# A change to a kernel

A Trainium2 kernel in Tile. Each change is traced through the code before it is run; then its result is given, and at the end why.

## The inputs

From the reference program:

~~~python
kernel_name = 'mk_prb_d1_jaxref_r8_c0c512'
~~~

The reference program's inputs, by name, type and shape:

~~~text
L0_attn_hidden_states: float32 [2, 512, 512]
L0_attn_qkv_w: float32 [12288, 512]
L0_attn_out_w: float32 [512, 4096]
L0_attn_gate_w: float32 [4096, 512]
L0_attn_norm_w: float32 [4096]
L0_ffn_W_base: float32 [512, 512]
L0_ffn_b_base: float32 [512]
L0_ffn_W_router: float32 [8, 512]
L0_ffn_A: float32 [8, 16, 512]
L0_ffn_B: float32 [8, 512, 16]
~~~

## The kernel

This version passes the check below.

~~~python
from collections import defaultdict
from contextlib import ExitStack
import numpy as np
import concourse.bass as bass
import concourse.tile as tile
from concourse import mybir
from concourse._compat import with_exitstack
from concourse.masks import make_identity
F32 = mybir.dt.float32
AF = mybir.ActivationFunctionType
ALU = mybir.AluOpType
AX = mybir.AxisListType
PSUM = bass.MemoryType.PSUM
DRAM = bass.MemoryType.DRAM
P = 128
B, S, HID = 2, 512, 512
H, D = 32, 128
KC = HID // P
TB = S // P
NT = B * TB
HG = 4
NG = H // HG
NP = H // 2
NE, R = 8, 16
ER = NE * R
SCALING = 32 / R
EPS = 1e-5
LOWEST = -3.0e38
SLOPE = (1 / 2 ** (8 / H)) ** (np.arange(H) + 1.0) * (1.0 - 1 / (32 - 1 + 1e-5) + 1e-5)
BLOCK_DECAY = [float(x) for x in np.exp(-SLOPE * P).astype(np.float32)]
@with_exitstack
def attn_moe_kernel(ctx: ExitStack, tc: tile.TileContext, x, qk_w, v_w, gate_w, out_w, norm_w,
                    decay, base_w, base_b, router_a_w, lora_b, out):
    nc = tc.nc
    dram = ctx.enter_context(tc.tile_pool(name="dram", bufs=1, space=DRAM))
    keep = ctx.enter_context(tc.tile_pool(name="keep", bufs=1))
    ps = ctx.enter_context(tc.tile_pool(name="ps", bufs=1, space=PSUM))
    attention = ctx.enter_context(ExitStack())
    work = attention.enter_context(tc.tile_pool(name="work", bufs=1))
    projections = ctx.enter_context(ExitStack())
    def right(name):
        return projections.enter_context(tc.tile_pool(name=name, bufs=1, side="right"))
    seeded = [ps.tile([P, 512], F32, tag=f"sd{i}", name=f"sd{i}") for i in range(3)]
    banks = {"fr": 2, "sc": 2, "at": 1}
    def bank(tag):
        return ps.tile([P, 512], F32, tag=tag, name=f"ps_{tag}", bufs=banks[tag])
    RING = {"qk": (2, 5), "v": (1, 5), "gate": (1, 3), "scores": (1, 3), "gT": (1, 2), "sq": (1, 1)}
    def ring(tag, shape=None):
        n, bufs = RING[tag]
        return work.tile(shape or [P, n * 512], F32, tag=tag, name=tag, bufs=bufs)
    def mm(o, lhsT, rhs, start, stop):
        nc.tensor.matmul(o, lhsT, rhs, start=start, stop=stop)
    ssq = [keep.tile([P, S], F32, tag=f"ssq{b}", name=f"ssq{b}") for b in range(B)]
    ident = keep.tile([P, P], F32, tag="ident", name="ident")
    ones = keep.tile([P, 1], F32, tag="ones", name="ones")
    nw = keep.tile([P, H], F32, tag="nw", name="nw")
    g_kept = [dram.tile([P, 2, 2, B, S // 2], F32, tag=f"g_kept{p}", name=f"g_kept{p}") for p in range(NP)]
    v_kept, gate_kept = ([dram.tile([P, 2, HG, B, S], F32, tag=f"{n}_kept{i}", name=f"{n}_kept{i}")
                          for i in range(NG // 2)] for n in ("v", "gate"))
    x_kept, x_base = (dram.tile([P, NT, HID], F32, tag=n, name=n) for n in ("x_kept", "x_base"))
    routed = dram.tile([P, NT, NE + ER], F32, tag="routed", name="routed")
    def inv_sqrt(sp, mean_sq, n, name, scale=None):
        a = sp.tile([P, n], F32, tag=f"{name}a", name=f"{name}a")
        y = sp.tile([P, n], F32, tag=f"{name}y", name=f"{name}y")
        z = sp.tile([P, n], F32, tag=f"{name}z", name=f"{name}z")
        if scale is None:
            nc.vector.tensor_scalar_add(a, mean_sq, EPS)
        else:
            nc.vector.tensor_scalar(a, mean_sq, scale, EPS, ALU.mult, ALU.add)
        nc.scalar.activation(z, a, AF.Sqrt)
        nc.vector.reciprocal(y, z)
        nc.vector.tensor_tensor(z, y, y, ALU.mult)
        nc.vector.tensor_tensor(z, z, a, ALU.mult)
        nc.vector.tensor_scalar(z, z, -0.5, 1.5, ALU.mult, ALU.add)
        nc.vector.tensor_tensor(y, y, z, ALU.mult)
        return y
    xs = right("xs")
    aw = right("aw")
    VG = 2 * (NG // 2)
    NSET = VG + NG
    blocks, sums2, operand = {}, {}, {}
    def kind(n):
        return 2 if n >= VG else n % 2
    def load_block(n, fo, ko):
        t = blocks[n, fo, ko] = aw.tile([P, 2, 2, 256], F32, tag="raw", name="raw", bufs=5)
        ks = slice(2 * ko, 2 * ko + 2)
        for i in range(2):
            if kind(n) == 0:
                nc.sync.dma_start(t[:, i], v_w[n - n % 2 + i][:, ks, fo * 256 : (fo + 1) * 256])
            elif kind(n) == 1:
                h = 4 * (n - n % 2) + 4 * i + 2 * fo
                nc.sync.dma_start(t[:, i], gate_w[h : h + 2, :, ks, :].rearrange("f p k d -> p f (k d)"))
            else:
                nc.sync.dma_start(t[:, :, i, :],
                                  qk_w[4 * (n - VG) + 2 * fo + i][:, :, ks, :].rearrange("p u k d -> p u (k d)"))
    def inner(n, block, fi, ki):
        x_, y_ = (ki, fi) if kind(n) == 0 else (fi, ki)
        return block[:, :, x_, y_ * P : (y_ + 1) * P]
    def encode(n, q):
        def outer(k, a, b, op):
            t = sums2[n, k] = aw.tile([P, 2, 2, 256], F32, tag="s", name="s", bufs=3)
            nc.gpsimd.tensor_tensor(t, a, b, op)
        b = {(i, j): blocks.get((n, i, j)) for i in range(2) for j in range(2)}
        if q == 6:
            outer(1, b[1, 0], b[1, 1], ALU.add)
            yield
            outer(2, sums2[n, 1], b[0, 0], ALU.subtract)
            yield
        elif q == 7:
            outer(3, b[0, 0], b[1, 0], ALU.subtract)
        elif q == 3:
            t = sums2[n, 4] = sums2[n, 2]
            nc.gpsimd.tensor_tensor(t, b[0, 1], t, ALU.subtract)
        for _ in range(1 if q == 6 else 3):
            yield
        block = {1: b[0, 0], 2: b[0, 1], 3: sums2.get((n, 4)), 4: b[1, 1], 5: sums2.get((n, 1)),
                 6: sums2.get((n, 2)), 7: sums2.get((n, 3))}[q]
        a11, a12, a21, a22 = (inner(n, block, i, j) for i in range(2) for j in range(2))
        e = aw.tile([P, 4, 2, P], F32, tag="e", name="e", bufs=3)
        nc.gpsimd.tensor_tensor(e[:, 0], a21, a22, ALU.add)
        yield
        nc.gpsimd.tensor_tensor(e[:, 1], e[:, 0], a11, ALU.subtract)
        yield
        nc.gpsimd.tensor_tensor(e[:, 2], a11, a21, ALU.subtract)
        yield
        nc.gpsimd.tensor_tensor(e[:, 3], a12, e[:, 1], ALU.subtract)
        operand[n, q] = {1: a11, 2: a12, 3: e[:, 3], 4: a22, 5: e[:, 0], 6: e[:, 1], 7: e[:, 2]}
    rounds = []
    for n in range(NSET):
        start = {0: [(0, 1), (1, 1), (0, 6)], 1: [(0, 4), (1, 6)]}.get(n, [(n, 1), (n - 1, 4), (n, 6)])
        rounds += start + [(n, q) for q in (2, 5, 7, 3)]
    rounds.append((NSET - 1, 4))
    xnT = xs.tile([P, KC, S], F32, tag="xnT", name="xnT")
    b22 = xs.tile([P, 2, S], F32, tag="b22", name="b22")
    xsum = [xs.tile([P, 2, S], F32, tag=f"xsum{i}", name=f"xsum{i}") for i in range(4)]
    xt = [xs.tile([P, 4, S // 2], F32, tag=f"xt{q}", name=f"xt{q}") for q in range(1, 8)]
    b11, b21 = xnT[:, 0:2], xnT[:, 2:4]
    b12 = ring("qk", [P, 2, S])
    with tc.tile_pool(name="setup", bufs=1, side="right") as sp:
        x_sb = [sp.tile([P, HID], F32, tag=f"x{t}", name=f"x{t}") for t in range(NT)]
        make_identity(nc, ident)
        nc.gpsimd.memset(ones, 1.0)
        wra = sp.tile([P, KC, NE + ER], F32, tag="wra", name="wra")
        wbase = sp.tile([P, KC, HID], F32, tag="wbase", name="wbase")
        for t in range(NT):
            nc.sync.dma_start(x_sb[t], x[t * P : (t + 1) * P, :])
            if t == 2:
                nc.sync.dma_start(wra, router_a_w)
        load_block(0, 0, 0)
        nc.sync.dma_start(wbase, base_w)
        for fo, ko in ((1, 0), (1, 1), (0, 1)):
            load_block(0, fo, ko)
        load_block(1, 0, 0)
        nc.sync.dma_start(nw, norm_w)
        for i in range(2):
            for _ in encode(*rounds[i]):
                pass
        nc.gpsimd.tensor_scalar(nw, nw, 0.5, None, ALU.mult)
        def tokens(t, c):
            b, tt = divmod(t, TB)
            of = slice(tt * P, (tt + 1) * P)
            return xnT[:, c, of] if b == 0 else b12[:, c, of] if c < 2 else b22[:, c - 2, of]
        ra_sb = sp.tile([P, NT, NE + ER], F32, tag="ra_sb", name="ra_sb")
        stats = sp.tile([P, NT, 6], F32, tag="stats", name="stats")
        mv = sp.tile([P, NT, 2], F32, tag="mv", name="mv")
        for g, ts in enumerate(((0,), (1, 2), (3, 4, 5), (6, 7))):
            for t in ts:
                nc.vector.bn_stats(stats[:, t, :], x_sb[t])
                nc.vector.bn_aggr(mv[:, t, :], stats[:, t, :])
            rstd = inv_sqrt(sp, mv[:, ts[0] : ts[-1] + 1, 1], len(ts), f"ln{g}")
            for i, t in enumerate(ts):
                b, tt = divmod(t, TB)
                of = slice(tt * P, (tt + 1) * P)
                xn = ring("gate")
                nc.vector.tensor_scalar(xn, x_sb[t], mv[:, t, 0:1], rstd[:, i : i + 1],
                                        ALU.subtract, ALU.mult)
                tp = bank("fr")
                for c in range(KC):
                    nc.tensor.transpose(tp[:, c * P : (c + 1) * P], xn[:, c * P : (c + 1) * P], ident)
                tp = tp.rearrange("p (c s) -> p c s", c=KC)
                if b == 0:
                    nc.scalar.copy(xnT[:, :, of], tp)
                else:
                    nc.scalar.copy(b12[:, :, of], tp[:, 0:2])
                    nc.scalar.copy(b22[:, :, of], tp[:, 2:4])
                ra = bank("sc")
                for c in range(KC):
                    mm(ra[:, : NE + ER], tokens(t, c), wra[:, c, :], c == 0, c == KC - 1)
                nc.scalar.copy(ra_sb[:, t, :], ra[:, : NE + ER])
        nc.sync.dma_start(routed, ra_sb)
        nc.vector.tensor_tensor(xsum[0], b12, b11, ALU.subtract)
        nc.vector.tensor_tensor(xsum[1], b22, xsum[0], ALU.subtract)
        nc.vector.tensor_tensor(xsum[2], b22, b12, ALU.subtract)
        nc.vector.tensor_tensor(xsum[3], b21, xsum[1], ALU.subtract)
        xo = dict(zip(range(1, 8), (b11, b21, b22, xsum[3], xsum[0], xsum[1], xsum[2])))
        HB = S // 2
        for q in (1, 6, 2, 5, 7, 3, 4):
            i11, i12, i21, i22 = (xo[q][:, c, j * HB : (j + 1) * HB] for c in range(2) for j in range(2))
            t = xt[q - 1]
            nc.vector.tensor_tensor(t[:, 0], i12, i11, ALU.subtract)
            nc.vector.tensor_tensor(t[:, 1], i22, t[:, 0], ALU.subtract)
            nc.vector.tensor_tensor(t[:, 2], i22, i12, ALU.subtract)
            nc.vector.tensor_tensor(t[:, 3], i21, t[:, 1], ALU.subtract)
        for t in range(NT):
            bp = seeded[t % 3]
            for c in range(KC):
                mm(bp, tokens(t, c), wbase[:, c, :], c == 0, c == KC - 1)
            o = ring("scores")
            nc.scalar.copy(o, bp)
            nc.sync.dma_start(x_base[:, t, :], o)
    aw2 = right("aw2")
    state_of = {}
    outer_sums = {}
    def temp(tag):
        return aw2.tile([P, 512], F32, tag=tag, name=tag, bufs=1 if tag.endswith("2") else 2)
    def inner_product(o, r, i, first):
        n, q = rounds[r]
        a = operand[n, q][i]
        x_ = {1: xo[q][:, 0, :HB], 2: xo[q][:, 1, :HB], 3: xo[q][:, 1, HB:], 4: xt[q - 1][:, 3],
              5: xt[q - 1][:, 0], 6: xt[q - 1][:, 1], 7: xt[q - 1][:, 2]}[i]
        for u in range(2):
            if kind(n) == 0:
                nc.tensor.matmul(o.rearrange("p (g j d) -> p j g d", g=2, j=2)[:, u], x_[:, u * P : (u + 1) * P],
                                 a, start=first and u == 0, stop=True, skip_group_check=True)
            else:
                nc.tensor.matmul(o[:, u * HB : (u + 1) * HB], a[:, u], x_, start=first and u == 0, stop=True,
                                 skip_group_check=True)
    ADDED = {1: [(None, "x1")], 6: [("x1", "u2")], 5: [("u2", "u4")], 7: [("u2", "u3"), ("u4", (1, 1))],
             2: [("x1", (0, 0))], 3: [("u4", (0, 1))], 4: [("u3", (1, 0))]}
    qk = {}
    def place(n, fo, to, ij):
        fi, ti = divmod(ij, 2)
        if kind(n) < 2:
            return ring("v")
        item = 4 * (n - VG) + 2 * fo + fi, to
        if item not in qk:
            qk[item] = ring("qk", [P, 2, S])
        return qk[item][:, :, ti * HB : (ti + 1) * HB]
    def result(n, fo, to, ij, v):
        fi, ti = divmod(ij, 2)
        if kind(n) == 1:
            nc.scalar.activation(v, v, AF.Tanh, scale=0.5)
        else:
            nc.scalar.activation(v, v, AF.Silu)
        if kind(n) < 2:
            kept = (v_kept, gate_kept)[kind(n)][n // 2]
            nc.sync.dma_start(kept[:, :, 2 * fo + fi, to, ti * HB : (ti + 1) * HB],
                              v.rearrange("p (u y) -> p u y", u=2))
        elif ij in (1, 2):
            complete((4 * (n - VG) + 2 * fo + fi, to))
    def after(r, i):
        n, q = rounds[r]
        st = state_of[r]
        adds = ADDED[q]
        def put(ij, v, more):
            for (_, to), t in zip(adds, more):
                new = isinstance(to, str)
                o = outer_sums[n, to][ij] if new else place(n, *to, ij)
                def halves(t):
                    return t.rearrange("p (u y) -> p u y", u=2) if len(o.shape) == 3 else t
                if t is None:
                    nc.scalar.copy(o, v)
                else:
                    nc.vector.tensor_tensor(o, halves(v), halves(t), ALU.add)
                if not new:
                    result(n, *to, ij, o)
        def addends(ij):
            return [outer_sums[n, src][ij] if src else None for src, _ in adds]
        def taken(tag, v, ij):
            got = []
            for j, t in enumerate(addends(ij)):
                o = temp(tag + "2" * j)
                if t is None:
                    nc.scalar.copy(o, v)
                else:
                    nc.vector.tensor_tensor(o, v, t, ALU.add)
                got.append(o)
            return got
        if i == 1:
            st["pb"] = seeded[0]
            nc.scalar.copy(st["pb"], st["pa"])
        elif i == 5:
            if len(adds) == 1:
                st["y"] = taken("y", st["pc"], 3)
            else:
                st["y"] = temp("y")
                nc.scalar.copy(st["y"], st["pc"])
        elif i == 2:
            put(0, st["pa"], addends(0))
        elif i == 6:
            st["pd"] = seeded[1 + r % 2]
            nc.scalar.copy(st["pd"], st["pb"])
            st["w"] = taken("w", st["pb"], 1)
        elif i == 3:
            put(1, st["pc"], st["w"])
        elif i == 7:
            if len(adds) == 1:
                put(3, st["pd"], st["y"])
            else:
                c = temp("w2")
                nc.vector.tensor_tensor(c, st["pd"], st["y"], ALU.add)
                put(3, c, addends(3))
        elif i == 4:
            put(2, st["pd"], addends(2))
    moe = {}
    def route():
        f = work.tile([P, 4, NT, NE], F32, tag="squares", name="squares", bufs=2)
        g = work.tile([P, 8, NT], F32, tag="kd", name="kd", bufs=2)
        lg, prio, hit1, hit2 = (f[:, i] for i in range(4))
        c1, m2, c2, w1, w2 = (g[:, i] for i in range(5))
        hl = moe["hl"] = ring("qk", [P, NT, NE, R])
        nc.sync.dma_start(lg, routed[:, :, :NE])
        nc.sync.dma_start(hl, routed[:, :, NE:].rearrange("p t (e r) -> p t e r", e=NE))
        for e in range(NE):
            nc.gpsimd.memset(prio[:, :, e : e + 1], float(NE - e))
        def wide(v):
            return v.unsqueeze(2).to_broadcast([P, NT, NE])
        def largest(m, c, hit):
            nc.vector.tensor_reduce(m, lg, AX.X, ALU.max)
            nc.vector.tensor_tensor(hit, lg, wide(m), ALU.is_equal)
            nc.vector.tensor_tensor(hit, hit, prio, ALU.mult)
            nc.vector.tensor_reduce(c, hit, AX.X, ALU.max)
            nc.vector.tensor_tensor(hit, hit, wide(c), ALU.is_equal)
        m1 = temp("w")[:, :NT]
        largest(m1, c1, hit1)
        nc.vector.scalar_tensor_tensor(lg, hit1, LOWEST, lg, ALU.mult, ALU.add)
        largest(m2, c2, hit2)
        nc.vector.tensor_tensor(w2, m1, m2, ALU.subtract)
        nc.scalar.activation(w2, w2, AF.Tanh, scale=0.5)
        nc.vector.tensor_scalar(w1, w2, SCALING / 2, SCALING / 2, ALU.mult, ALU.add)
        nc.vector.tensor_scalar(w2, w2, -SCALING / 2, SCALING / 2, ALU.mult, ALU.add)
        nc.vector.tensor_tensor(hit1, hit1, wide(w1), ALU.mult)
        nc.vector.tensor_tensor(hit2, hit2, wide(w2), ALU.mult)
        nc.vector.tensor_tensor(hit1, hit1, hit2, ALU.add)
        hl = hl.rearrange("p t e r -> p (t e) r")
        nc.vector.tensor_tensor(hl, hl, hit1.rearrange("p t e -> p (t e)").unsqueeze(2).to_broadcast([P, NT * NE, R]),
                                ALU.mult)
    def transpose_experts():
        hT = moe["hT"] = ring("qk", [P, NT, P])
        moe["wlb"], moe["bias"] = ring("scores"), ring("scores")
        nc.sync.dma_start(moe["wlb"], lora_b)
        nc.sync.dma_start(moe["bias"], base_b.partition_broadcast(P))
        for q in range(2):
            tp = bank("at")
            for i in range(4):
                nc.tensor.transpose(tp[:, i * P : (i + 1) * P],
                                    moe["hl"][:, q * 4 + i].rearrange("p e r -> p (e r)"), ident)
            nc.scalar.copy(hT[:, 4 * q : 4 * q + 4, :], tp.rearrange("p (t n) -> p t n", t=4))
    def experts(t):
        o, x_ = ring("gate"), ring("gate")
        nc.sync.dma_start(o, x_base[:, t, :])
        nc.sync.dma_start(x_, x[t * P : (t + 1) * P, :])
        nc.gpsimd.tensor_tensor(o, o, moe["bias"], ALU.add)
        nc.gpsimd.tensor_tensor(o, o, x_, ALU.add)
        lp = bank("at")
        mm(lp, moe["hT"][:, t, :], moe["wlb"], True, True)
        nc.vector.tensor_tensor(o, o, lp, ALU.add)
        nc.sync.dma_start(x_kept[:, t, :], o)
    later = defaultdict(list)
    ready = {}
    items = []
    now = [0]
    seen = set()
    def complete(item):
        items.append(item)
        g = running[len(items) - 1] = attend(*item)
        ready[len(items) - 1] = now[0] + 4
        later[now[0] + 2].append(g)
        later[now[0] + 6].append(g)
    def attend(head, b):
        s_, u, f = head // 8, head // HG % 2, head % HG
        q, k = qk[head, b][:, 0], qk.pop((head, b))[:, 1]
        squares = work.tile([P, 4, TB - 1, 32], F32, tag="squares", name="squares", bufs=2)
        nc.vector.transpose(squares.rearrange("p c j d -> p j c d"), k[:, : (TB - 1) * P])
        kept = dram.tile([P, 4, TB - 1, 32], F32, tag="k_kept", name="k_kept", bufs=3)
        nc.sync.dma_start(kept, squares)
        mask = work.tile([P, 2, P], F32, tag="mask", name="mask", bufs=3)
        nc.sync.dma_start(mask[:, 0, :], decay[head][:, :P])
        nc.sync.dma_start(mask[:, 1, :], decay[head][P - 1, P : 2 * P].partition_broadcast(P))
        yield
        kt = work.tile([P, 4, TB - 1, 32], F32, tag="kt", name="kt", bufs=2)
        for c in range(4):
            nc.sync.dma_start(kt[32 * c : 32 * c + 32], kept[:, c].rearrange("(a i) j d -> i a j d", a=4))
        v = ring("v")
        nc.sync.dma_start(v, v_kept[s_][:, u, f, b, :])
        yield
        pc = bank("sc")
        for j in range(TB):
            mm(pc[:, j * P : (j + 1) * P], k[:, j * P : (j + 1) * P], q[:, j * P : (j + 1) * P], True, True)
        sc = ring("scores", [P, TB, P])
        nc.vector.tensor_tensor(sc, pc.rearrange("p (j n) -> p j n", j=TB),
                                mask[:, 0, :].unsqueeze(1).to_broadcast([P, TB, P]), ALU.mult)
        qd = work.tile([P, TB - 1, P], F32, tag="qd", name="qd", bufs=3)
        nc.gpsimd.tensor_tensor(qd, q[:, P:].rearrange("p (j n) -> p j n", j=TB - 1),
                                mask[:, 1, :].unsqueeze(1).to_broadcast([P, TB - 1, P]), ALU.mult)
        gate = ring("gate")
        nc.sync.dma_start(gate, gate_kept[s_][:, u, f, b, :])
        yield
        kd = work.tile([P, TB - 1, P], F32, tag="kd", name="kd", bufs=2)
        nc.scalar.activation(kd.rearrange("p j (a d) -> p a j d", a=4), kt, AF.Copy,
                             scale=mask[:, 0, P - 1 : P])
        yield
        pu = bank("sc")
        for j in range(TB - 1):
            mm(pu[:, j * P : (j + 1) * P], kd[:, j, :], v[:, j * P : (j + 1) * P], True, True)
        state = work.tile([P, TB - 1, D], F32, tag="state", name="state", bufs=2)
        nc.vector.tensor_copy(state[:, 0, :], pu[:, :P])
        for j in range(1, TB - 1):
            nc.vector.scalar_tensor_tensor(state[:, j, :], state[:, j - 1, :], BLOCK_DECAY[head],
                                           pu[:, j * P : (j + 1) * P], ALU.mult, ALU.add)
        yield
        pa = bank("at")
        for j in range(TB):
            o = pa[:, j * P : (j + 1) * P]
            mm(o, v[:, j * P : (j + 1) * P], sc[:, j, :], True, j == 0)
            if j:
                mm(o, state[:, j - 1, :], qd[:, j - 1, :], False, True)
        if b not in seen:
            seen.add(b)
            nc.scalar.activation(ssq[b], pa, AF.Square)
        else:
            sq = ring("sq")
            nc.scalar.activation(sq, pa, AF.Square)
            nc.gpsimd.tensor_tensor(ssq[b], ssq[b], sq, ALU.add)
        gT = ring("gT")
        nc.vector.scalar_tensor_tensor(gT, gate, 1.0, pa, ALU.add, ALU.mult)
        nc.sync.dma_start(g_kept[head // 2][:, :, head % 2, b, :], gT.rearrange("p (f s) -> p f s", f=2))
        yield
    running = {}
    ITEMS = H * B
    def stages():
        for i in range(ITEMS + 2):
            if i < ITEMS:
                while i not in ready or ready[i] > now[0]:
                    yield None
                next(running[i])
            if 1 <= i <= ITEMS:
                next(running[i - 1])
            if i < ITEMS:
                yield True
            if 1 <= i <= ITEMS:
                next(running[i - 1])
                yield True
            if i >= 2:
                next(running[i - 2])
                yield True
    stage = stages()
    SLOTS = ((0, 1), (0, 5), (0, 2), (1, 7), (0, 6), (0, 3), (1, 4))
    credit = 0.0
    in_order = ctx.enter_context(ExitStack())
    for k in range(7 * len(rounds) + 7):
        now[0] = k
        r0, m = divmod(k, 7)
        if m == 0:
            if r0 < len(rounds) and rounds[r0] == (VG, 1):
                in_order.enter_context(tc.manual_schedule(engines={
                    mybir.EngineType.PE, mybir.EngineType.Activation, mybir.EngineType.DVE, mybir.EngineType.Pool}))
            if r0 == 2:
                route()
            if r0 == 5:
                transpose_experts()
            if r0 in range(8, 8 + 3 * NT, 3):
                experts((r0 - 8) // 3)
            if r0 + 2 < len(rounds):
                coming = encode(*rounds[r0 + 2])
            if r0 < len(rounds):
                n, q = rounds[r0]
                state_of[r0] = {}
                for _, to in ADDED[q]:
                    if to == "u3":
                        outer_sums[n, to] = outer_sums[n, "u2"]
                    elif isinstance(to, str):
                        if (n, q) == (1, 1):
                            t = [ring("qk", [P, 2, 512]) for _ in range(2)]
                            outer_sums[n, to] = [t[ij // 2][:, ij % 2] for ij in range(4)]
                        else:
                            t = aw2.tile([P, 4, 512], F32, tag="sum", name="sum", bufs=3)
                            outer_sums[n, to] = [t[:, ij] for ij in range(4)]
                if n + 1 < NSET:
                    for fo, ko in {5: ((0, 0),), 7: ((1, 0), (1, 1)), 3: ((0, 1),)}.get(q, ()):
                        if (n + 1, fo, ko) not in blocks:
                            load_block(n + 1, fo, ko)
        for g in later.pop(k, ()):
            next(g)
        if r0 + 2 < len(rounds):
            next(coming, None)
        back, i = SLOTS[m]
        r = r0 - back
        if 0 <= r < len(rounds):
            st = state_of[r]
            if i in (1, 5):
                st["pa" if i == 1 else "pc"] = bank("fr" if kind(rounds[r][0]) == 2 or i == 1 else "sc")
            inner_product(st[{1: "pa", 2: "pa", 5: "pc", 3: "pc", 6: "pb", 7: "pd", 4: "pd"}[i]], r, i, i in (1, 5))
            after(r, i)
        if items:
            credit = min(credit + 24 / 49, 1.5)
            if credit >= 1 and next(stage):
                credit -= 1
    projections.close()
    HT, HO = S // 2, HID // 2
    gated_pool = right("gated_pool")
    w_o, gated, gsum, wsum = {}, {}, {}, {}
    FIRST, LAST = (1, 6, 5, 7), (2, 3, 4)
    def load_out_w(p):
        g, h = divmod(2 * p, HG)
        w = gated_pool.tile([P, 2, HID], F32, tag=f"wo{p}", name="wo")
        nc.sync.dma_start(w, out_w[g][:, h : h + 2, :])
        for j in range(2):
            nc.scalar.activation(w[:, j, :], w[:, j, :], AF.Copy, scale=nw[:, 2 * p + j : 2 * p + j + 1])
        w_o[p] = w
    def load_gated(f, p):
        gated[f, p] = gated_pool.tile([P, 2, B, HT], F32, tag="gated", name="gated", bufs=4)
        nc.sync.dma_start(gated[f, p], g_kept[p][:, f])
    def operands(f, p):
        a = gated[f, p]
        s = gsum[f, p] = gated_pool.tile([P, 4, HT], F32, tag="gsum", name="gsum", bufs=3)
        nc.vector.tensor_tensor(s[:, 0], a[:, 0, 1], a[:, 1, 1], ALU.add)
        nc.vector.tensor_tensor(s[:, 1], s[:, 0], a[:, 0, 0], ALU.subtract)
        nc.vector.tensor_tensor(s[:, 2], a[:, 0, 0], a[:, 0, 1], ALU.subtract)
        nc.vector.tensor_tensor(s[:, 3], a[:, 1, 0], s[:, 1], ALU.subtract)
        w = w_o[p]
        b11, b12, b21, b22 = w[:, 0, :HO], w[:, 0, HO:], w[:, 1, :HO], w[:, 1, HO:]
        t = wsum[f, p] = gated_pool.tile([P, 4, HO], F32, tag="wsum", name="wsum", bufs=3)
        nc.gpsimd.tensor_tensor(t[:, 0], b12, b11, ALU.subtract)
        nc.gpsimd.tensor_tensor(t[:, 1], b22, t[:, 0], ALU.subtract)
        nc.gpsimd.tensor_tensor(t[:, 2], b22, b12, ALU.subtract)
        nc.gpsimd.tensor_tensor(t[:, 3], b21, t[:, 1], ALU.subtract)
    def out_product(f, p, n, sums):
        a, s, w, t = gated[f, p], gsum[f, p], w_o[p], wsum[f, p]
        l, r = {1: (a[:, 0, 0], w[:, 0, :HO]), 2: (a[:, 1, 0], w[:, 1, :HO]), 3: (s[:, 3], w[:, 1, HO:]),
                4: (a[:, 1, 1], t[:, 3]), 5: (s[:, 0], t[:, 0]), 6: (s[:, 1], t[:, 1]),
                7: (s[:, 2], t[:, 2])}[n]
        for i in range(2):
            nc.tensor.matmul(sums[n][:, i * HO : (i + 1) * HO], l[:, i * P : (i + 1) * P], r,
                             start=p == 0 and i == 0, stop=p == NP - 1, skip_group_check=True)
    EARLY = 3
    sums = [{}, {}]
    early = iter([(i, n) for i in range(EARLY) for n in FIRST])
    for k in sorted(later):
        for g in later[k]:
            next(g)
    now[0] += 4
    for i in range(EARLY):
        load_gated(0, i)
        load_out_w(i)
    load_out_w(EARLY)
    left = 0
    while True:
        s_ = next(stage, "end")
        if s_ == "end":
            break
        if s_:
            left += 1
            if left == 3:
                sums[0].update({1: bank("fr"), 6: bank("fr"), 5: seeded[0], 7: seeded[1]})
                for i in range(EARLY):
                    operands(0, i)
            if left >= 5:
                for e in [next(early, None)]:
                    if e:
                        out_product(0, *e, sums[0])
    for e in early:
        out_product(0, *e, sums[0])
    in_order.close()
    attention.close()
    late = ctx.enter_context(tc.tile_pool(name="late", bufs=1))
    pr = bank("at")
    sums[0][2], sums[0][3], sums[0][4] = bank("sc"), bank("sc"), seeded[2]
    load_gated(0, EARLY)
    load_out_w(EARLY + 1)
    for i in range(EARLY):
        for n in LAST:
            out_product(0, i, n, sums[0])
        if i == 0:
            rms = []
            for b in range(B):
                for tt in range(TB):
                    mm(pr[:, b * TB + tt : b * TB + tt + 1], ssq[b][:, tt * P : (tt + 1) * P], ones, True, True)
            rms = inv_sqrt(late, pr[:, : B * TB], B * TB, "rms", 1.0 / (H * D))
    x_back = late.tile([P, NT, HID], F32, tag="x_back", name="x_back")
    todo = [(0, p) for p in range(EARLY, NP)] + [(1, p) for p in range(NP)]
    HELD = 3
    def finish(f, n, b, half, u, v):
        y = late.tile([P, 2, HO], F32, tag=f"y{n}", name=f"y{n}")
        for i in range(2):
            t = b * TB + 2 * f + i
            nc.vector.scalar_tensor_tensor(y[:, i], u[:, i * HO : (i + 1) * HO], rms[:, t : t + 1],
                                           x_back[:, t, half * HO : (half + 1) * HO], ALU.mult, ALU.add)
        for i in range(2):
            t = b * TB + 2 * f + i
            nc.vector.scalar_tensor_tensor(y[:, i], v[:, i * HO : (i + 1) * HO], rms[:, t : t + 1],
                                           y[:, i], ALU.mult, ALU.add)
            nc.sync.dma_start(out[t * P : (t + 1) * P, half * HO : (half + 1) * HO], y[:, i])
    def whole(n):
        return late.tile([P, 2 * HO], F32, tag=n, name=n)
    def first_results(f):
        m = sums[f]
        p1, p5, u2, u3, u4 = (whole(n) for n in ("p1", "p5", "u2", "u3", "u4"))
        nc.scalar.copy(p1, m[1])
        nc.vector.tensor_tensor(u2, m[6], p1, ALU.add)
        nc.scalar.copy(p5, m[5])
        nc.vector.tensor_tensor(u3, m[7], u2, ALU.add)
        nc.vector.tensor_tensor(u4, u2, p5, ALU.add)
        return p1, p5, u3, u4
    for i, (f, p) in enumerate(todo):
        if i + 1 < len(todo):
            load_gated(*todo[i + 1])
        if f == 0:
            if p + 2 < NP:
                load_out_w(p + 2)
            if p == NP // 2:
                nc.sync.dma_start(x_back, x_kept)
        if (f, p) == (1, 0):
            sums[1][1] = bank("at")
            sums[1][6], sums[1][5], sums[1][7], sums[1][4] = bank("fr"), bank("fr"), seeded[0], seeded[1]
            sums[1][2], sums[1][3] = bank("sc"), bank("sc")
        operands(f, p)
        for n in FIRST + (LAST if f == 0 or p < NP - HELD else ()):
            out_product(f, p, n, sums[f])
        if (f, p) == (0, NP - 1):
            p1, p5, u3, u4 = first_results(0)
            finish(0, 1, 0, 0, p1, sums[0][2])
            finish(0, 2, 0, 1, u4, sums[0][3])
            finish(0, 3, 1, 0, u3, sums[0][4])
            finish(0, 4, 1, 1, u3, p5)
    for n in LAST:
        for p in range(NP - HELD, NP):
            out_product(1, p, n, sums[1])
        if n == 2:
            p1, p5, u3, u4 = first_results(1)
            finish(1, 4, 1, 1, u3, p5)
            finish(1, 1, 0, 0, p1, sums[1][2])
        else:
            finish(1, n, *((0, 1, u4) if n == 3 else (1, 0, u3)), sums[1][n])
def _decay():
    base = 1.0 / 2.0 ** (8.0 / H)
    slope = base ** (np.arange(H) + 1.0) * (1.0 - 1 / (32 - 1 + 1e-5) + 1e-5)
    dist = np.arange(S)[None, :] - np.arange(P)[:, None]
    table = np.where(dist >= 0, np.exp(-slope[:, None, None] * np.maximum(dist, 0)), 0.0)
    return table.astype(np.float32)
def _chunked(w):
    return w.reshape(w.shape[0], KC, P).transpose(2, 1, 0)
def kernel(**inputs):
    import concourse.bacc as bacc
    from concourse.bass_utils import run_bass_kernel_spmd
    a = {n.removeprefix("L0_"): np.asarray(v) for n, v in inputs.items()}
    qkv = a["attn_qkv_w"].reshape(H, 3, D, KC, P)
    router_a = np.concatenate([a["ffn_W_router"], a["ffn_A"].reshape(ER, HID)], axis=0)
    laid = {
        "x": a["attn_hidden_states"].reshape(B * S, HID),
        "qk_w": qkv[:, :2].transpose(0, 4, 1, 3, 2),
        "v_w": qkv[:, 2].reshape(NG, HG, D, KC, P).transpose(0, 4, 3, 1, 2).reshape(NG, P, KC, HG * D),
        "gate_w": a["attn_gate_w"].reshape(H, D, KC, P).transpose(0, 3, 2, 1),
        "out_w": a["attn_out_w"].reshape(HID, NG, HG, D).transpose(1, 3, 2, 0),
        "norm_w": a["attn_norm_w"].reshape(H, D).transpose(1, 0),
        "decay": _decay(),
        "base_w": _chunked(a["ffn_W_base"]),
        "base_b": a["ffn_b_base"],
        "router_a_w": _chunked(router_a),
        "lora_b": a["ffn_B"].transpose(0, 2, 1).reshape(ER, HID),
    }
    nc = bacc.Bacc("TRN2", target_bir_lowering=False, num_devices=1)
    arrays, args = {}, []
    for name, v in laid.items():
        v = np.ascontiguousarray(v)
        arrays[f"in_{name}"] = v
        args.append(nc.dram_tensor(f"in_{name}", v.shape, mybir.dt.from_np(v.dtype), kind="ExternalInput").ap())
    args.append(nc.dram_tensor("out_0", (B * S, HID), F32, kind="ExternalOutput").ap())
    with tile.TileContext(nc) as tc:
        attn_moe_kernel(tc, *args)
    r = run_bass_kernel_spmd(nc, [arrays], core_ids=[0])
    return r.results[0]["out_0"].reshape(B, S, HID)
~~~

## The check

Each version is built for the chip and then run in the instruction-level simulator with its race detector on. The run must end, and the outputs must be finite and agree with the reference within bounds. A version can fail by a data race, a semaphore race, a deadlock, NaN or inf, wrong values, a read of memory that it has not written, or a refusal by the build. The simulator fills memory that was never written with NaN and refuses most reads of bytes that still belong to an earlier tile. Tile gives a tile its slot at its first write; tiles of one tag take their slots in the order in which the code first writes them, while other ready work may be reordered; a deadlock over slots is found when the kernel is built.

## Change 1, to the kernel above

~~~diff
--- before.py
+++ after.py
@@ -365,13 +365,14 @@
         items.append(item)
         g = running[len(items) - 1] = attend(*item)
         ready[len(items) - 1] = now[0] + 4
-        later[now[0] + 2].append(g)
-        later[now[0] + 6].append(g)
+        for slots in (2, 3, 6):
+            later[now[0] + slots].append(g)
     def attend(head, b):
         s_, u, f = head // 8, head // HG % 2, head % HG
         q, k = qk[head, b][:, 0], qk.pop((head, b))[:, 1]
         squares = work.tile([P, 4, TB - 1, 32], F32, tag="squares", name="squares", bufs=2)
         nc.vector.transpose(squares.rearrange("p c j d -> p j c d"), k[:, : (TB - 1) * P])
+        yield
         kept = dram.tile([P, 4, TB - 1, 32], F32, tag="k_kept", name="k_kept", bufs=3)
         nc.sync.dma_start(kept, squares)
         mask = work.tile([P, 2, P], F32, tag="mask", name="mask", bufs=3)
@@ -424,6 +425,7 @@
             nc.gpsimd.tensor_tensor(ssq[b], ssq[b], sq, ALU.add)
         gT = ring("gT")
         nc.vector.scalar_tensor_tensor(gT, gate, 1.0, pa, ALU.add, ALU.mult)
+        yield
         nc.sync.dma_start(g_kept[head // 2][:, :, head % 2, b, :], gT.rearrange("p (f s) -> p f s", f=2))
         yield
     running = {}
@@ -443,6 +445,7 @@
                 yield True
             if i >= 2:
                 next(running[i - 2])
+                later[now[0] + 2].append(running[i - 2])
                 yield True
     stage = stages()
     SLOTS = ((0, 1), (0, 5), (0, 2), (1, 7), (0, 6), (0, 3), (1, 4))
@@ -453,8 +456,8 @@
         r0, m = divmod(k, 7)
         if m == 0:
             if r0 < len(rounds) and rounds[r0] == (VG, 1):
-                in_order.enter_context(tc.manual_schedule(engines={
-                    mybir.EngineType.PE, mybir.EngineType.Activation, mybir.EngineType.DVE, mybir.EngineType.Pool}))
+                in_order.enter_context(tc.manual_schedule(engines={getattr(mybir.EngineType, e) for e in (
+                    "PE", "Activation", "DVE", "Pool", "SP")}))
             if r0 == 2:
                 route()
             if r0 == 5:
@@ -482,8 +485,6 @@
                             load_block(n + 1, fo, ko)
         for g in later.pop(k, ()):
             next(g)
-        if r0 + 2 < len(rounds):
-            next(coming, None)
         back, i = SLOTS[m]
         r = r0 - back
         if 0 <= r < len(rounds):
@@ -492,10 +493,13 @@
                 st["pa" if i == 1 else "pc"] = bank("fr" if kind(rounds[r][0]) == 2 or i == 1 else "sc")
             inner_product(st[{1: "pa", 2: "pa", 5: "pc", 3: "pc", 6: "pb", 7: "pd", 4: "pd"}[i]], r, i, i in (1, 5))
             after(r, i)
+        if r0 + 2 < len(rounds):
+            next(coming, None)
         if items:
             credit = min(credit + 24 / 49, 1.5)
             if credit >= 1 and next(stage):
                 credit -= 1
+    in_order.close()
     projections.close()
     HT, HO = S // 2, HID // 2
     gated_pool = right("gated_pool")
@@ -536,32 +540,32 @@
     EARLY = 3
     sums = [{}, {}]
     early = iter([(i, n) for i in range(EARLY) for n in FIRST])
-    for k in sorted(later):
-        for g in later[k]:
-            next(g)
+    def pass_on():
+        for k in sorted(later):
+            for g in later.pop(k):
+                next(g)
+    pass_on()
     now[0] += 4
     for i in range(EARLY):
         load_gated(0, i)
         load_out_w(i)
     load_out_w(EARLY)
     left = 0
-    while True:
-        s_ = next(stage, "end")
-        if s_ == "end":
-            break
-        if s_:
-            left += 1
-            if left == 3:
-                sums[0].update({1: bank("fr"), 6: bank("fr"), 5: seeded[0], 7: seeded[1]})
-                for i in range(EARLY):
-                    operands(0, i)
-            if left >= 5:
-                for e in [next(early, None)]:
-                    if e:
-                        out_product(0, *e, sums[0])
+    for s_ in stage:
+        left += 1
+        if left == 5:
+            sums[0].update({1: bank("fr"), 6: bank("fr"), 5: seeded[0], 7: seeded[1]})
+        if 5 <= left < 5 + EARLY:
+            operands(0, left - 5)
+        if left >= 7:
+            for e in [next(early, None), next(early, None)]:
+                if e:
+                    out_product(0, *e, sums[0])
+        if left > 1:
+            pass_on()
+    pass_on()
     for e in early:
         out_product(0, *e, sums[0])
-    in_order.close()
     attention.close()
     late = ctx.enter_context(tc.tile_pool(name="late", bufs=1))
     pr = bank("at")
~~~

### Trace

Step 1. The hunks in order.
- `complete`: `later` gets three entries (+2, +3, +6) instead of two.
- `attend`: one `yield` after the `squares` transpose and one after the `gT` write.
- `stages`: after `next(running[i - 2])` the generator is put in `later[now+2]`.
- `manual_schedule`: SP joins the ordered engines.
- `next(coming, None)` moves from before `inner_product` to after `after(r, i)`, affecting tags `e`, `s` and `raw`.
- `in_order.close()` moves from after the drain to before `projections.close()`.
- Drain: `pass_on`, operands at left 5..7, two early products per step from left 7.

Step 2. Does each generator get exactly its segments? `attend` now has 8 yields: transpose; `kept`/`mask`; `kt`/`v`; `pc`/`sc`/`qd`/`gate`; `kd`; `pu`/`state`; `pa`/`gT`; store. The nexts are 3 from `later`, one at A(i), two in stage i+1, one in stage i+2, one from the new append: 8. The eighth call stops on the last yield, so no StopIteration. The store follows its `gT` write in the code.

Step 3. Are the last appends flushed? `pass_on` sorts into a list, pops, and nothing in `attend` appends. It runs before the drain, at each step with left > 1, and once after. Every store to `g_kept` is therefore emitted before `load_gated(0, EARLY)`. The earlier loads read `g_kept[0..2]`, heads 0 to 5, whose stores lie far back. `for s_ in stage` counts every yield; after `now[0] += 4` each item meets `ready`, so no None appears.

Step 4. Completion times inside a set, with slot 0 at the round (n,1). ij 1 lands at 7R+5 and ij 2 at 7R+13. Direct rounds are R1 (q4 of the previous set), R3, R5, R6, which gives 6, 12, 20, 26, 34, 40, 47, 48. For the first set, credit gives A steps at 30, 38, 44, 51, 57, 63, 69, 75, 81, 87, 93, then 100 (credit 1.01 at 99 but ready only at 100). The pattern repeats every 49 slots.

Step 5. SP is now in order, so a DMA whose slot is not free blocks the DMAs behind it. Tags checked at their worst point:
- `squares` (2): written +2, read +3. For completions 47 and 48 the first is read at 50 before the second is written.
- `mask` (3): written at 100 for c=97; items 10, 11, 12 live, item 9 finished by A10 at 93. It fits.
- `kt` (2): written at c+6 or at A. At 100 items 10 and 11; at 103 items 11 and 12. It fits.
- `gate` (3): from A(i), or c+6 where A came at c+4, to the C step of i+2. Three live, the fourth freed by C(i-1).
- `v` (5): at 103 items 9 to 12.
- `k_kept` (3): at most two.
- `gT` (2): next write six slots later, store two slots later.

Step 6. `raw` (5) is also first written by SP. Reads end: b10 and b00 at R3 m0, b01 at R4 m6, b11 at R9 m6. Loads come at R4 (one), R5 (two), R6 (one). Live: 3, 4, 5. The later `next(coming)` still puts the R3 read before R4. No SP block arises here.

Step 7. Encode timing. Each encode needs 7 nexts and a round has 7 slots, so `operand` is set two rounds before use. `e` is first written at m=3. Before the change that stood ahead of the product i=7 of round r0-1, with four tiles live in code order against 3 buffers; now it follows that read and three are live. `s`: at R7, s4 plus the two new sums make 3. The in-place `b01 - s2` at R4 m0 still follows the last q6 read at R3 m6.

Step 8. The end of the last set differs, because q4 follows at R7: completions 47, 48, 54, 55, 62. Call these items y, z, u, w, t. A(z)=57, and A(u) would be 63, past the last slot 62. `kt(u)` at 60: z and u live, since y was read at 57. `kt(w)` at 61: z, u and w, three against 2. Does SP deadlock? The slot is freed by `kd(z)`, an Activation instruction emitted in the drain, after `in_order.close()`.

Step 9. What stands behind `kt(w)` on ordered SP? Only the `v` load of w: slot 62 issues no SP work, and the store of the `gT` written at 61 falls in the flush. `kd(z)` needs `kt(z)` and `mask(z)`, both issued. Activation's remaining ordered work at 61 and 62 (Square, SiLU of t) needs `v` and `gate` loaded long before, and a `qk` slot with three of five in use. So `kd(z)` can run and free the slot, unless leaving the ordered scope is a barrier across engines; the printed lines do not show how `manual_schedule` ends.

Step 10. The flush for t writes `mask(t)` with z, u, w live (four against 3) and `kt(t)`. These are outside the ordered scope, so the DMAs wait while `kd(z)` and `kd(u)` proceed; neither depends on t. `v(t)`: y, z, u, w, t make 5, since x was read at C(z)=61.

Step 11. Drain count: A, B, C for u, w, t is 9 steps, then 3 more: 12. Operands at left 5, 6, 7 precede the products: item 0 at 7 and 8, item 1 at 9 and 10, item 2 at 11 and 12. Twelve products fit. `gated` holds 3 of 4, `gsum` and `wsum` 3 of 3. Banks `fr` have no other user in the drain, and `seeded` tiles are tracked tiles.

Step 12. PE is no longer pinned in the drain. Could the i=1 half, with `start` False, run ahead of the i=0 half that clears the bank? By the Trainium skill (PSUM — Partial Sum Buffer) the `first_mm` clears the whole 2 KiB bank's bits, so a swap would lose data. The two halves write one tile in one bank in code order, and same-tile bank accesses are kept in order. The kind 0 and 1 rounds, before the ordered scope, depend on that same property. DVE reads of `pa` and the matmuls into it are linked by data as well.

Step 13. Forecast. Segments, operands and values are preserved, and nearly all SP-written rings fit in code order. The riskiest access is the `kt` write of the item completing at 55; it is closed by `kd`'s activation, which needs nothing queued behind that DMA. A slot deadlock at scope exit is the remaining possibility. A pass is expected.

Verdict before the run: it passes the check (chance of passing: 77 in 100).

### Result

The version passed the check.

## Why change 1 passed

A near version deadlocked:

~~~text
DeadlockException: Deadlock detected!
Tile kt_8030 (needed by I-8031, InstDMACopy from kernel.py::384) is waiting for a slot of tag 'kt' (without tag= or offset=, a tile's tag is its name) of pool 'work' (bufs=2); all of that tag's slots are held by kt_7954, kt_8023.
If the tiles on a line above must be live at the same time, raise bufs= for their tag or give some of them another tag.
  line 673, in kernel: with tile.TileContext(nc) as tc:
~~~

From that version to this one:

~~~diff
--- before.py
+++ after.py
@@ -500,4 +500,5 @@
             if credit >= 1 and next(stage):
                 credit -= 1
+    in_order.close()
     projections.close()
     HT, HO = S // 2, HID // 2
@@ -566,5 +567,4 @@
     for e in early:
         out_product(0, *e, sums[0])
-    in_order.close()
     attention.close()
     late = ctx.enter_context(tc.tile_pool(name="late", bufs=1))
~~~

The place closest to breaking is the end of the main loop. The item completing at slot 54 writes `kt` at slot 60 and the one completing at 55 at slot 61, while the item from 48 still holds a slot of `bufs=2`. That slot is freed by the `kd` activation, which is first reached in the drain.

In the near version SP stays ordered through the drain, so everything after the blocked `kt` DMA waits, including `nc.sync.dma_start(w, out_w[g][:, h : h + 2, :])` in `load_out_w`. Its scaling `nc.scalar.activation(w[:, j, :], ...)` is written before the drain's `kd`.

In the near version the ordered scope covers the drain. Activation must then run that scaling before `kd`. The scaling waits for the weight DMA, the DMA for `kt`, and `kt` for `kd`. The message fits: `kt_8030` waits, with `kt_7954` and `kt_8023` holding the slots. They are likely the items of 55, 48 and 54. The ids 8023 and 8030 lie close together because slots 60 and 61 have no product left.

Here `in_order.close()` stands before `projections.close()`, so `kd` need not follow the scaling. The two-slot limit and the wait come from the message. The ordered-queue effect is read from the code and the pair of runs. Behaviour on a chip is not run.

The trace in hindsight. Steps 8 to 10 decided it. They found three `kt` tiles against 2 slots at slot 61 and placed `kd(z)` outside the ordered scope. The recount agrees: completions at 48, 54 and 55, writes at 54, 60 and 61, and `kd` of the first only in the drain.

The trace did not name what the early close prevents, the `load_out_w` scaling ahead of `kd` on Activation with its DMA behind `kt` on SP. Step 9 left open whether leaving the scope acts as a barrier, an unseen builder behaviour. The pass settles that it causes no deadlock here. Step 12 says that same-tile bank accesses are kept in order, but Tile does not order two TensorE accesses to one PSUM bank beyond queue order. The pass shows only that the order in this build lost no data, and it settles nothing about the chip.

To carry over. When a DMA queue joins an ordered scope, check each DMA that waits for a slot: the instruction that frees the slot must not stand, on another ordered engine, behind one that needs a later DMA of the same queue. Check this where the scope ends too.
